# A change to a kernel

A Trainium2 kernel in raw Bass. Each change is traced through the code before it is run; then its result is given, and at the end why.

## The inputs

From the reference program:

~~~python
kernel_name = 'mk_decoder_preln_d4_seqx_r8_a0a6e4'
~~~

The reference program's inputs, by name, type and shape:

~~~text
x: float32 [16, 128, 128]
ctx_1024: float32 [16, 128, 128]
fside_SxS2_0: float32 [128, 128]
L0_attn_W_attn: float32 [128, 384]
L0_attn_W_proj: float32 [128, 128]
L0_xattn_ifgate_w: float32 [16, 384]
L0_xattn_ifgate_b: float32 [16]
L0_xattn_outnorm_w: float32 [128]
L0_ffn_w_gate: float32 [128, 8]
L0_ffn_w_noise: float32 [128, 8]
L0_ffn_Wd: float32 [8, 128, 64]
L0_ffn_bd: float32 [8, 64]
L0_ffn_Wu: float32 [8, 64, 128]
L0_ffn_bu: float32 [8, 128]
L1_attn_rotation_params: float32 [16, 8]
L1_attn_entangle_params: float32 [16, 8]
L1_xattn_ln_g: float32 [128]
L1_xattn_ln_b: float32 [128]
L1_xattn_cln_g: float32 [128]
L1_xattn_cln_b: float32 [128]
L1_xattn_Wq: float32 [128, 1024]
L1_xattn_Wkv: float32 [128, 128]
L1_xattn_Wo: float32 [1024, 128]
L1_xattn_Wff1: float32 [128, 1024]
L1_xattn_Wff2: float32 [512, 128]
L1_ffn_W1: float32 [512, 128]
L1_ffn_b1: float32 [512]
L1_ffn_W2: float32 [128, 512]
L1_ffn_b2: float32 [128]
L1_ffn_scale: float32 []
L2_attn_W_in: float32 [128, 512]
L2_attn_conv_w: float32 [256, 1, 4]
L2_attn_conv_b: float32 [256]
L2_attn_W_x: float32 [256, 96]
L2_attn_W_dt: float32 [64, 256]
L2_attn_b_dt: float32 [256]
L2_attn_A_log: float32 [256, 16]
L2_attn_D_param: float32 [256]
L2_attn_W_out: float32 [256, 128]
L2_xattn_W_q: float32 [128, 1024]
L2_xattn_W_k: float32 [128, 1024]
L2_xattn_W_v: float32 [128, 1024]
L2_xattn_W_out: float32 [1024, 128]
L2_xattn_b_out: float32 [128]
L2_ffn_w_gate: float32 [352, 128]
L2_ffn_w_up: float32 [352, 128]
L2_ffn_w_down: float32 [128, 352]
L3_attn_Wq: float32 [128, 512]
L3_attn_bq: float32 [512]
L3_attn_Wk: float32 [128, 512]
L3_attn_bk: float32 [512]
L3_attn_Wv: float32 [128, 512]
L3_attn_bv: float32 [512]
L3_attn_Wo: float32 [512, 128]
L3_attn_bo: float32 [128]
L3_attn_alpha: float32 [8, 64]
L3_attn_aug_param: float32 [1, 8, 64]
L3_attn_ln_scale: float32 [128]
L3_attn_ln_bias: float32 [128]
L3_xattn_w: float32 [1, 1, 128]
L3_xattn_u: float32 [1, 1, 128]
L3_ffn_gate_w: float32 [14, 128]
L3_ffn_w1: float32 [14, 128, 256]
L3_ffn_b1: float32 [14, 256]
L3_ffn_w2: float32 [14, 256, 128]
L3_ffn_b2: float32 [14, 128]
~~~

## The kernel

This version passes the check below. Parts that the changes do not touch are left out, as marked.

~~~python
from contextlib import ExitStack
import numpy as np
import concourse.bass as bass
from concourse import mybir
from concourse.alu_op_type import AluOpType as ALU
F32 = mybir.dt.float32
BF16 = mybir.dt.bfloat16
U32 = mybir.dt.uint32
I32 = mybir.dt.int32
ACT = mybir.ActivationFunctionType
AX = mybir.AxisListType
P = 128
NB = 16
D = 128
QUAD = 4
NQ = NB // QUAD
TOK = NB * P
QT = QUAD * P
FP4 = 16
FP4_LINKS = 8
NEG = -1.0e30
# ... lines 22 to 28 stand in the diff
    "l1_xattn": dict(ln_g=(128, 1), ln_b=(128, 1), cln_g=(128, 1), cln_b=(128, 1), wq=(128, 1024), wkk=(128, 128),
                     wv=(128, 64), wo=(128, 1024), wff1=(128, 1024), wff2=(128, 512)),
    "l1_ffn": dict(w1=(128, 512), b1=(128, 4), w2=(128, 512), b2=(1, 128), scale=(128, 1)),
    "l2_mamba": dict(w_in=(128, 512), conv_w=(128, 8), conv_b=(128, 2), w_x=(128, 256), w_bc=(128, 192), w_dt=(128, 256),
                     b_dt=(128, 2), a_log=(128, 32), d_skip=(128, 2), w_out=(128, 256)),
    "l2_xattn": dict(wq=(128, 1024), wk=(128, 1024), wv=(128, 1024), wo=(128, 1024), b_out=(1, 128), bias=(128, 128)),
    "l2_ffn": dict(wg=(128, 384), wu=(128, 384), wd=(128, 352)),
    "l3_attn": dict(wq=(128, 512), wk=(128, 512), wv=(128, 512), bq=(128, 4), bk=(128, 4), bv=(128, 4),
                    wo=(128, 512), bo=(1, 128), alpha=(128, 4), aug=(128, 4), ln_scale=(128, 128),
                    ln_bias=(128, 128), heads=(128, 32)),
    "l3_rwkv": dict(w=(128, 1), u=(128, 1)),
    "l3_moe": dict(gate=(128, 14), w1=(128, 3584), b1=(128, 28), w2=(128, 3584), b2=(14, 128)),
}
EARLY = ("l0_attn", "l0_mlstm", "l0_moe", "l1_attn", "l1_xattn", "l1_ffn")
def spans(group):
    at, out = 0, {}
    for name, (rows, cols) in LAYOUT[group].items():
# ... lines 46 to 49 left out
    _, lo, hi = spans(group)[0][name]
# ... lines 51 to 53 left out
def after(eng, sem, value):
    if whole(value) and value <= 0:
        return
    eng.wait_ge(sem, value)
def heads4(ap):
    return ap.rearrange("p (h k) -> p h k", h=4)
def along(ap, shape):
    return ap.unsqueeze(len(ap.shape)).broadcast_to(shape)
# ... lines 62 to 68 left out
class Scope:
    def __init__(self, nc, G, tag):
        self.nc, self.G, self.tag, self.stack, self.sems = nc, G, tag, ExitStack(), []
# ... lines 72 to 77 left out
    def sb(self, name, shape, dt=F32):
        return self.stack.enter_context(self.nc.sbuf_tensor(f"{self.tag}_{name}", shape, dt))
    def sem(self, name):
        handle = self.nc.alloc_semaphore(f"{self.tag}_{name}")
        self.sems.append(handle)
        return handle
    def block(self):
        return self.stack.enter_context(self.nc.Block())
# ... lines 86 to 93 left out
class Link:
    def __init__(self, eng, sem, base=0):
        self.eng, self.sem, self.base, self.n = eng, sem, base, 0
    def __call__(self, ins):
        self.n += 1
        ins.then_inc(self.sem, 1)
        self.eng.wait_ge(self.sem, self.base + self.n)
    def note(self, ins):
        self.n += 1
        ins.then_inc(self.sem, 1)
    def catch(self):
        self.eng.wait_ge(self.sem, self.base + self.n)
def row_stats(nc, s, src, eps, twice=False):
# ... lines 107 to 116 left out
    def stats_of(dve, half):
# ... lines 118 to 122 left out
        both, apart, spread, apart2 = (small[:, n, bs] for n in range(4))
# ... lines 124 to 150 left out
def layernorm(nc, G, tag, weights, src=None, outT=None, eps=1e-5, gT=None, bT=None, also=None, also_act=None,
# ... lines 152 to 154 left out
    first, G.started = not G.started, True
    spent, G.spent = G.spent, []
    for handle in G.cleared:
        nc.release_semaphore(handle)
    G.cleared = []
    with Scope(nc, G, f"ln_{tag}") as s:
        mean, rs, rstd, stats_of, rstd_of = row_stats(nc, s, src, eps, twice)
        normed, turned, stored = (s.sem(n) for n in ("normed", "turned", "stored"))
        block = s.block()
        @block.sync
        def _(sp):
            if fetch:
                for group in EARLY:
                    sp.wait_ge(G.loaded[group], 16)
                sp.dma_start(G.pack[fetch], G.aps[fetch]).then_inc(G.loaded[fetch], 16)
            clear_spent(nc, G, sp, spent)
            for group in (weights, *more) if weights else ():
                sp.wait_ge(G.loaded[group], 16)
# ... lines 173 to 192 left out
        def _(pool):
            for half in range(2):
                rstd_of(pool, half)
            if also_pool:
                also_pool(pool)
        @block.tensor
        def _(pe):
            if first:
                pe.wait_ge(G.loaded["const"], 16)
            for q in range(NQ):
                pe.wait_ge(normed, QUAD * (q + 1))
                for j in range(QUAD):
                    mm = nc.tensor.transpose(G.ps[:, q, j * P:(j + 1) * P], G.xn[:, q * QUAD + j, :], G.c["ident"])
                mm.then_inc(turned, 1)
        @block.scalar
        def _(act):
            if also_act:
                also_act(act)
            if weights and gT is not None:
                act.wait_ge(G.loaded[weights], 16)
            for q in range(NQ):
                act.wait_ge(turned, q + 1)
                dst, bank = outT[:, q * QUAD:(q + 1) * QUAD, :], heads4(G.ps[:, q, :])
                if gT is None:
                    nc.scalar.copy(dst, bank).then_inc(stored, 1)
                else:
                    nc.scalar.activation(dst, bank, ACT.Identity, bias=bT, scale=gT).then_inc(stored, 1)
class Heads:
    def __init__(self, tag, dv, narrow, v_cols, kvT, proj, end, reader, w, q_cols=P, k_cols=P, scale=None, q_scale=None,
                 b_out=None, mask=None, bias=None, on_keys=None):
        self.tag, self.dv, self.narrow = tag, dv, narrow
        self.q_cols, self.k_cols, self.v_cols, self.kvT = q_cols, k_cols, v_cols, kvT
        self.proj, self.end, self.reader, self.w = proj, end, reader, w
        self.scale, self.q_scale, self.b_out = scale, q_scale, b_out
        self.mask, self.bias, self.on_keys = mask, bias, on_keys
# ... lines 228 to 230 left out
    dv, narrow = cfg.dv, cfg.narrow
# ... lines 232 to 235 left out
        q_sb = s.sb("q", [P, 2, cfg.q_cols])
        k_sb = s.sb("k", [P, 2, cfg.k_cols])
        v_sb = s.sb("v", [P, 2, cfg.v_cols]) if cfg.v_cols else None
        src = s.sb("src", [P, 2, P])
        k_one = s.sb("k_one", [P, 2, 512]) if narrow else None
        biased = s.sb("biased", [P, 2, 512]) if cfg.bias else None
        probs = s.sb("probs", [P, 2, 512])
        probsT = s.sb("probsT", [P, 2, 512])
        neg_max = s.sb("neg_max", [P, 2, 4])
        row_sum = s.sb("row_sum", [P, 2, 16])
        recip = s.sb("recip", [P, 16])
# ... lines 247 to 251 left out
            oT = s.sb("oT", [P, 1, P])[:]
# ... lines 253 to 278 left out
        block = s.block()
# ... lines 280 to 299 left out
            def turn(u, hg):
                after(pe, exped, u + 1)
                after(pe, copied, u + 1 - len(T))
                for g in range(4):
                    mm = nc.tensor.transpose(of(T, hg)[:, g * P:(g + 1) * P],
                                             probs[:, hg % 2, g * P:(g + 1) * P], G.c["ident"])
                mm.then_inc(turned, 1)
# ... lines 307 to 410 left out
                copy = nc.scalar.copy if me == "A" else nc.vector.tensor_copy
# ... lines 412 to 415 left out
            copy = nc.scalar.copy if me == "A" else nc.vector.tensor_copy
# ... lines 417 to 536 left out
    def __init__(self, tag, kvT, w, proj, own_keys, b_out=None, bias=None):
        self.tag, self.kvT, self.w, self.proj, self.own_keys, self.b_out, self.bias = tag, kvT, w, proj, own_keys, b_out, bias
# ... lines 539 to 541 left out
def wide_attention(nc, G, cfg):
    U, DV = 4, 64
    T_LAG, V_LAG = 3, 4
    STEPS = NB * U
    SCALE = DV ** -0.5
    chunks = 8 if cfg.own_keys else 1
    n_proj = len(cfg.proj)
    with Scope(nc, G, cfg.tag) as s:
        q_sb = s.sb("q", [P, 2, 8, P])
        k_sb = s.sb("k", [P, 2, chunks, 2 * P])
        v_sb = s.sb("v", [P, 2, 1024 if cfg.own_keys else DV])
        biased = s.sb("biased", [P, 2, 512]) if cfg.bias else None
        probs = s.sb("probs", [P, 4, 4, P])
        probsT = s.sb("probsT", [P, 2, 4, P])
        neg_max = s.sb("neg_max", [P, 2, 4])
        row_sum = s.sb("row_sum", [P, 4, 4])
        recip = s.sb("recip", [P, 2, 4])
        oT = s.sb("oT", [P, 2, 8, P])
# ... lines 560 to 563 left out
        S_BANK, T_BANK, P_BANK, O_BANK, OUT_BANK = (0, 1), 2, (3, 6), (4, 5), 7
        names = [name for name, *_ in cfg.proj]
        N_Q, N_K, N_V = 2, sum(n[0] == "k" for n in names), sum(n[0] in "v" or n == "kv" for n in names)
        block = s.block()
# ... lines 568 to 581 left out
        def _(pe):
# ... lines 583 to 598 left out
            def scores(t):
# ... lines 600 to 612 left out
            def turn(t):
                pe.wait_ge(normed, t + 1)
                after(pe, copied, t)
                for g in range(4):
                    mm = nc.tensor.transpose(G.ps[:, T_BANK, g * P:(g + 1) * P], probs[:, t % 4, g, :], G.c["ident"])
                mm.then_inc(turned, 1)
            def times_v(t):
# ... lines 620 to 626 left out
                if cfg.own_keys:
                    for g in range(4):
                        rows, h = slice(DV * (g % 2), DV * (g % 2) + DV), wide_head(u, g)
# ... lines 630 to 636 left out
            def finish(b):
                pe.wait_ge(o_copied, 2 * (b + 1))
                after(pe, added, b)
                for c in range(8):
                    mm = nc.tensor.matmul(G.ps[:, OUT_BANK, 0:P], oT[:, b % 2, c, :], cfg.w["o"][:, c * P:(c + 1) * P],
                                          start=c == 0, stop=c == 7 and cfg.b_out is None)
                if cfg.b_out is not None:
                    mm = nc.tensor.matmul(G.ps[:, OUT_BANK, 0:P], G.c["ones_row"], cfg.b_out, start=False, stop=True)
                mm.then_inc(out_made, 1)
# ... lines 646 to 659 left out
        def take(eng, me, n, name, b):
# ... lines 661 to 663 left out
            copy = nc.scalar.copy if me == "A" else nc.vector.tensor_copy
# ... lines 665 to 670 left out
            if name == "kv":
                copy(k_sb[0:DV, b % 2, 0, 0:P], bank[0:DV, 0:P])
                copy(k_sb[DV:P, b % 2, 0, P:2 * P], bank[DV:P, 0:P]).then_inc(k_set, 1)
                copy(v_sb[:, b % 2, :], bank[:, P:P + DV]).then_inc(v_set, 1)
            elif name[0] == "v":
                c0 = 512 * int(name[1])
                copy(v_sb[:, b % 2, c0:c0 + 512], bank).then_inc(v_set, 1)
            elif name[0] == "q":
                c0 = 4 * int(name[1])
                nc.scalar.activation(q_sb[:, b % 2, c0:c0 + 4, :], heads4(bank), ACT.Copy, scale=SCALE).then_inc(q_set, 1)
            else:
                c0 = 4 * int(name[1])
                copy(k_sb[0:DV, b % 2, c0:c0 + 4, 0:P], heads4(bank[0:DV, :]))
                copy(k_sb[DV:P, b % 2, c0:c0 + 4, P:2 * P], heads4(bank[DV:P, :])).then_inc(k_set, 1)
        def take_o(eng, me, t):
            b, u = t // U, t % U
            half = u // 2
            eng.wait_ge(summed, t + 1)
            if b > 1:
                eng.wait_ge(out_made, b - 1)
            copy = nc.scalar.copy if me == "A" else nc.vector.tensor_copy
            copy(oT[:, b % 2, 4 * half:4 * half + 4, :], heads4(G.ps[:, O_BANK[half], :])).then_inc(o_copied, 1)
        @block.scalar
        def _(act):
            for n, name in enumerate(names):
                take(act, "A", n, name, 0)
            for t in range(STEPS + V_LAG + 1):
                if t < STEPS:
                    act.wait_ge(maxed, t + 1)
                    after(act, turned, t - 3)
                    values = biased[:, t % 2, :] if cfg.bias else G.ps[:, S_BANK[t % 2], :]
                    for g in range(4):
                        ins = nc.scalar.activation(probs[:, t % 4, g, :], values[:, g * P:(g + 1) * P], ACT.Exp,
                                                   bias=neg_max[:, t % 2, g:g + 1], accum_out=row_sum[:, t % 4, g:g + 1])
                    ins.then_inc(exped, 1)
# ... lines 706 to 711 left out
        def _(dve):
            nc.vector.memset(k_sb[:], 0.0).then_inc(padded, 1)
# ... lines 714 to 716 left out
            for t in range(STEPS + V_LAG + 2):
                if t < STEPS:
                    dve.wait_ge(scored, t + 1)
                    after(dve, exped, t - 1)
                    values = G.ps[:, S_BANK[t % 2], :]
                    if cfg.bias:
                        nc.vector.tensor_tensor(biased[:, t % 2, :], values, cfg.bias(t % U), ALU.add).then_inc(bias_added, 1)
                        dve.wait_ge(bias_added, t + 1)
                        values = biased[:, t % 2, :]
                    nc.vector.tensor_reduce(neg_max[:, t % 2, :], heads4(values), AX.X, ALU.max, negate=True).then_inc(maxed, 1)
                    for n, name, b in at_step(t):
                        take(dve, "V", n, name, b)
                if T_LAG <= t < STEPS + T_LAG:
                    v = t - T_LAG
                    dve.wait_ge(turned, v + 1)
                    after(dve, summed, v - 1)
                    nc.vector.tensor_copy(probsT[:, v % 2, :, :], heads4(G.ps[:, T_BANK, :])).then_inc(copied, 1)
                if 1 <= t < STEPS + 1:
                    v = t - 1
                    dve.wait_ge(exped, v + 1)
                    after(dve, normed, v - 1)
                    nc.vector.reciprocal(recip[:, v % 2, :], row_sum[:, v % 4, :]).then_inc(inverted, 1)
                v = t - V_LAG
                if not cfg.own_keys and 0 <= v < STEPS and v % 2 == 1:
                    take_o(dve, "V", v)
                if t >= V_LAG + U and (t - V_LAG - U) % U == 1:
                    b = (t - V_LAG - U) // U
                    dve.wait_ge(out_made, b + 1)
                    nc.vector.tensor_tensor(G.x[:, b, :], G.x[:, b, :], G.ps[:, OUT_BANK, 0:P], ALU.add).then_inc(added, 1)
        @block.gpsimd
        def _(pool):
            for t in range(STEPS):
# ... lines 749 to 761 stand in the diff
        q_scale = s.sb("q_scale", [P, 1])
        own = s.sem("own")
# ... lines 764 to 771 stand in the diff
        self.ew = s.sb("ew", [P, 1])
        self.keep = s.sb("keep", [P, QUAD, 2 + P])
        self.ek = s.sb("ek", [P, NB, 2 + P])
        self.ekv = s.sb("ekv", [P, NB, 2 + P])
        self.cur = s.sb("cur", [P, NB, P])
        self.cur_v = s.sb("cur_v", [P, NB, P])
        self.scans = [s.sb(f"scan{n}", [P, QUAD, 2 + P]) for n in range(4)]
        self.num = s.sb("num", [P, QUAD, P])
        self.den = s.sb("den", [P, QUAD, P])
        self.zeroed, self.exped, self.own, self.own_set, self.summed, self.den_set, self.num_set, self.inverted, self.used = (
            s.sem("wkv_" + n) for n in (
                "zeroed", "exped", "own", "own_set", "summed", "den_set", "num_set", "inverted", "used"))
    def exponentials(self, act):
        nc, G = self.nc, self.G
# ... lines 786 to 789 left out
        nc.scalar.activation(self.cur[:], G.ctxT[:], ACT.Exp, bias=self.w["u"]).then_inc(self.exped, 1)
    def earlier_values(self, pool):
        nc, G = self.nc, self.G
        for rows in (self.ek, self.ekv):
            nc.gpsimd.memset(rows[:, :, 0:1], 0.0)
            nc.gpsimd.memset(rows[:, :, 1 + P:2 + P], 0.0)
        pool.wait_ge(self.exped, 1)
# ... lines 797 to 799 left out
    def decay(self, pool):
# ... lines 801 to 806 left out
    def scan(self, dve, q):
# ... lines 808 to 816 left out
        for out, n in ((self.num, 0), (self.den, 1)):
            ins = nc.vector.tensor_tensor(out[:], scans[n][:, :, 0:P], scans[n + 2][:, :, 2:2 + P], ALU.add)
        ins.then_inc(self.summed, 1)
    def add_own(self, pool, q):
        nc, quad = self.nc, slice(q * QUAD, (q + 1) * QUAD)
        pool.wait_ge(self.summed, q + 1)
# ... lines 823 to 825 left out
    def invert(self, dve, q, j):
        dve.wait_ge(self.den_set, q + 1)
        self.nc.vector.reciprocal(self.den[:, j, :], self.den[:, j, :]).then_inc(self.inverted, 1)
    def divide(self, pool, q):
        pool.wait_ge(self.num_set, q + 1)
        pool.wait_ge(self.inverted, QUAD * (q + 1))
# ... lines 832 to 847 left out
def swiglu(nc, G, w, wkv):
    CH = 4
    with Scope(nc, G, "swiglu") as s:
        gate = s.sb("gate", [P, 2, QT])
        hidden = s.sb("hidden", [P, CH, QT])
        made, gated, multiplied, out_made, added = (s.sem(n) for n in ("made", "gated", "multiplied", "out_made", "added"))
        block = s.block()
# ... lines 855 to 879 left out
        def _(act):
            with act.Fori(0, NQ) as q:
                for c in range(CH):
                    act.wait_ge(made, CH * q + c + 1)
                    if c < 2:
                        act.wait_ge(multiplied, CH * q)
                    else:
                        act.wait_ge(multiplied, CH * q + c - 1)
                    nc.scalar.activation(gate[:, c % 2, :], G.ps[:, 2 * (c % 2), :], ACT.Silu).then_inc(gated, 1)
# ... lines 889 to 906 left out
        def _(pool):
            wkv.own_values(pool)
            for q in range(NQ):
                wkv.add_own(pool, q)
                wkv.divide(pool, q)
def l1_ffn(nc, G):
    w = G.w["l1_ffn"]
    K = 32
    layernorm(nc, G, "l1_ffn", "l1_ffn")
    with Scope(nc, G, "l1_ffn") as s:
# ... lines 917 to 923 left out
        zeroed, padded, shifted, staged, low1, low2, w1_set, w2_set, h_made, gelued, out_made, added = (
# ... lines 925 to 930 left out
        block = s.block()
        @block.sync
        def _(sp):
            sp.dma_start(moved[1:K, :, :], G.xn[0:K - 1, :, :]).then_inc(shifted, 16)
# ... lines 935 to 991 left out
                    nc.vector.scalar_tensor_tensor(w1[:, slot, :], G.ps[:, 0, :], w["scale"], w["w1"], ALU.mult,
                                                   ALU.add).then_inc(w1_set, 1)
                    dve.wait_ge(low2, b + 1)
                    after(dve, out_made, b - 1)
                    nc.vector.scalar_tensor_tensor(w2[:, slot, :], G.ps[:, 1, :], w["scale"], w["w2"], ALU.mult,
                                                   ALU.add).then_inc(w2_set, 1)
# ... lines 998 to 1008 left out
        def _(act):
            def body(i, k):
                b, slot = 2 * i + k, k % 2
                if whole(b) and b >= NB:
                    return
                act.wait_ge(h_made, b + 1)
                after(act, out_made, b - 1)
                for c in range(4):
                    ins = nc.scalar.activation(hT[:, slot, c * P:(c + 1) * P], G.ps[:, 2 + slot, c * P:(c + 1) * P],
                                               ACT.Gelu, bias=w["b1"][:, c:c + 1])
                ins.then_inc(gelued, 1)
            bodies(act, body)
# ... lines 1021 to 1023 left out
        bias = s.sb("bias", [P, 16, P])
# ... lines 1025 to 1027 left out
                nc.vector.tensor_scalar(bias[:, i, :], w["bias"], 2.0 ** -(wide_head(i // 4, i % 4) + 1), None, ALU.mult)\
# ... lines 1029 to 1059 left out
    E, CH = 8, 4
# ... lines 1061 to 1067 left out
        total = s.sb("total", [P, NB])
# ... lines 1069 to 1074 left out
         added) = (s.sem(n) for n in ("scored", "own", "padded", "shifted", "exped", "gates_set", "turned", "gatesT_set",
                                      "staged", "made", "relued", "multiplied", "out_made", "added"))
        block = s.block()
# ... lines 1078 to 1084 left out
                mm = nc.tensor.transpose(G.ps[0:E, 4 + b // 4, (b % 4) * P:(b % 4 + 1) * P], gates[:, b, :], G.c["ident"])
# ... lines 1086 to 1152 left out
        def _(pool):
            nc.gpsimd.memset(gatesT[:], 0.0).then_inc(padded, 1)
            nc.gpsimd.memset(gatesT_q[:], 0.0).then_inc(padded, 1)
            pool.wait_ge(gatesT_set, 1)
            with pool.Fori(0, NQ // 2) as i:
                for k in range(2):
                    q = 2 * i + k
                    pool.wait_ge(out_made, 2 * i)
                    nc.gpsimd.tensor_copy(gatesT_q[0:E, k, :].rearrange("p (b t) -> p b t", b=QUAD),
                                          gatesT[0:E, bass.ds(q * QUAD, QUAD), :]).then_inc(staged, 1)
def l0_mlstm(nc, G):
    w = G.w["l0_mlstm"]
    H, DH, CAP, EPS = 8, 16, 15.0, 5e-5
    W = DH + 1
# ... lines 1167 to 1169 left out
    with Scope(nc, G, "l0_mlstm") as s:
# ... lines 1171 to 1173 left out
        zeros = s.sb("zeros", [P, P])
# ... lines 1175 to 1186 left out
        decay = s.sb("decay", [P, 2, H, P])
# ... lines 1188 to 1197 left out
        E_BANK, S_BANK, O_BANK = (0, 1), (2, 3, 4, 5), (6, 7)
        block = s.block()
# ... lines 1200 to 1243 left out
            nc.tensor.transpose(G.ps[:, 6, 0:P], floor_row[:], G.c["ident"]).then_inc(cols_turned, 1)
# ... lines 1245 to 1323 left out
            nc.vector.tensor_scalar(bias15[:], w["bias"], 1.0 / CAP, None, ALU.mult)
# ... lines 1325 to 1328 left out
                link.note(nc.vector.tensor_scalar(minus[:, n, :], G.c["ident"][0:R3, 0:R3], -1.0, None, ALU.mult))
            link.catch()
            nc.vector.tensor_copy(thrice[:], G.c["ident"].rearrange("p (q k) -> p q k", q=NQ).unsqueeze(2)
                                  .broadcast_to([P, NQ, 3, 32])).then_inc(minus_set, 1)
# ... lines 1333 to 1347 left out
            def normalize(pair):
                dve.wait_ge(summed, 2 * (pair + 1))
                after(dve, added, pair - 1)
                sums = G.ps[:, O_BANK[pair % 2], 0:2 * H * W].rearrange("p (b h w) -> p b h w", b=2, w=W)
                link(nc.vector.tensor_reduce(den[:], sums[:, :, :, DH:W], AX.X, ALU.max, apply_absolute_value=True))
                link(nc.vector.scalar_tensor_tensor(den[:], den[:], EPS, floor_col[:, 2 * pair:2 * pair + 2, :], ALU.add, ALU.max))
                link(nc.vector.reciprocal(den[:], den[:]))
                nc.vector.tensor_tensor(hid[:, pair % 2, :, :, :], sums[:, :, :, 0:DH], along(den[:], [P, 2, H, DH]), ALU.mult)\
                  .then_inc(o_read, 1)
# ... lines 1357 to 1395 left out
def l2_mamba(nc, G):
    w = G.w["l2_mamba"]
    NS, TAPS = 16, 4
    M = 2 * NS
# ... lines 1400 to 1407 left out
    with Scope(nc, G, "l2_mamba") as s:
# ... lines 1409 to 1439 left out
        B_BANK, C_BANK, DA_BANK, SUM_BANK, X_BANK = 0, 1, (2, 3), (4, 5), (6, 7)
        XD_BANK, DT_BANK, OUT_BANK, BC_BANK = 6, 6, 6, 7
        block = s.block()
        bank4 = lambda n: heads4(G.ps[:, n, :])
        flat = lambda a: a.rearrange("p b t -> p (b t)")
        at = lambda t: (t // NS, t % NS)
# ... lines 1446 to 1509 left out
                nc.tensor.matmul(G.ps[:, SUM_BANK[half], :], G.c["ident"], hc[:, t % 4, half, :], start=False,
                                 stop=n == NS - 1).then_inc((sum0, sum1)[half], 1)
# ... lines 1512 to 1726 left out
            def add(q):
                dve.wait_ge(out_made, q + 1)
                x = G.x[:, q * QUAD:(q + 1) * QUAD, :]
                nc.vector.tensor_tensor(x, x, bank4(OUT_BANK), ALU.add).then_inc(added, 1)
            for half in range(2):
                nc.vector.tensor_scalar(skip[:, half, :], G.c["ident"], w["d_skip"][:, half:half + 1], None, ALU.mult)
# ... lines 1733 to 1750 left out
                link.note(nc.vector.tensor_scalar(minus[:, n, :], G.c["ident"][0:3 * M, 0:3 * M], -1.0, None, ALU.mult))
# ... lines 1752 to 1822 left out
    scale, inverse = (m[:, 0:n] for m in small)
    blocks = lambda a: a.rearrange("p (n k) -> p n k", k=FP4)
    link(v.tensor_reduce(scale, src, AX.X, ALU.max, apply_absolute_value=True))
# ... lines 1826 to 1853 left out
        block = s.block()
# ... lines 1855 to 1901 left out
                    mm = nc.tensor.transpose(G.ps[:, 0, j * P:(j + 1) * P], xq[:, j, :], G.c["ident"])
# ... lines 1903 to 1914 left out
                def turn(j):
                    pe.wait_ge(h_copied, QUAD * q + max(j - 1, 0))
                    for c, (lo, rows) in enumerate(CH):
                        mm = nc.tensor.transpose(G.ps[0:rows, (5, 7)[j % 2], c * P:(c + 1) * P], hid[:, j, lo:lo + rows],
                                                 G.c["ident"])
                    mm.then_inc(h_turned, 1)
# ... lines 1921 to 1968 left out
def l3_attn(nc, G):
    w = G.w["l3_attn"]
    H, DH, CH = 8, 64, 4
    layernorm(nc, G, "l3_attn", "l3_attn")
    with Scope(nc, G, "l3_attn") as s:
        decay = s.sb("decay", [P, CH])
# ... lines 1975 to 1977 left out
        q_sb = s.sb("q", [P, CH, QT])
        qk = s.sb("qk", [P, CH, QT])
# ... lines 1980 to 2000 left out
        Q_BANK, K_BANK, S_BANK, T_BANK, V_BANK, P_BANK, O_BANK = (0, 1), (2, 3), 4, 5, (6, 4), (7, 5), 3
# ... lines 2002 to 2013 left out
            def project(q, js):
                pe.wait_ge(o_set, CH * (q + 1))
                after(pe, out_copied, q)
                for j in js:
                    for c in range(CH):
                        nc.tensor.matmul(G.ps[:, O_BANK, j * P:(j + 1) * P], o[:, c, j * P:(j + 1) * P],
                                         w["wo"][:, c * D:(c + 1) * D], start=c == 0, stop=False)
                    mm = nc.tensor.matmul(G.ps[:, O_BANK, j * P:(j + 1) * P], G.c["ones_row"], w["bo"], start=False, stop=True)
                if QUAD - 1 in js:
                    mm.then_inc(out_made, 1)
# ... lines 2024 to 2138 left out
            def add(link, q):
                dve.wait_ge(rstd, q + 1)
                for j in range(QUAD):
                    link.note(nc.vector.tensor_scalar(out[:, j, :], out[:, j, :], mean[:, j:j + 1], rs[:, j:j + 1],
                                                      ALU.subtract, ALU.mult))
                link.catch()
                link(nc.vector.tensor_tensor(out[:], out[:], w["ln_scale"].unsqueeze(1).broadcast_to([P, QUAD, D]), ALU.mult))
                link(nc.vector.tensor_tensor(out[:], out[:], w["ln_bias"].unsqueeze(1).broadcast_to([P, QUAD, D]), ALU.add))
                x = G.x[:, bass.ds(q * QUAD, QUAD), :]
                nc.vector.tensor_tensor(x, x, out[:], ALU.add).then_inc(added, 1)
# ... lines 2149 to 2192 left out
        def _(pool):
            nc.gpsimd.memset(neg_half[:], -0.5).then_inc(exponent, 1)
            pool.wait_ge(exponent, 1)
            with pool.Fori(0, NQ) as q:
                pool.wait_ge(var_ready, q + 1)
                nc.gpsimd.tensor_tensor(rs, ve, neg_half[:], ALU.pow).then_inc(rstd, 1)
# ... lines 2199 to 2223 left out
        def _(pool):
            for half in range(2):
                rstd_of(pool, half)
        @block.tensor
        def _(pe):
            for q in range(NQ):
                for j in range(QUAD):
                    mm = nc.tensor.transpose(G.ps[:, q, j * P:(j + 1) * P], G.wkv[:, q * QUAD + j, :], G.c["ident"])
                mm.then_inc(turned, 1)
        @block.scalar
        def _(act):
            for b in range(NB):
                if b % HALF == 0:
                    act.wait_ge(shifted, 1 + b // HALF)
                nc.scalar.activation(r[:, b, :], G.x[:, b, :], ACT.Sigmoid, bias=shift[:, b:b + 1], scale=rs[:, b:b + 1])\
                  .then_inc(r_set, 1)
def l3_moe(nc, G):
# ... lines 2241 to 2243 left out
    with Scope(nc, G, "l3_moe") as s:
# ... lines 2245 to 2306 left out
        def _(pool):
            pool.wait_ge(gatesT_set, 1)
            with pool.Fori(0, NQ) as q:
                pool.wait_ge(bias_made, q)
                nc.gpsimd.tensor_copy(gates_one[:], gatesT[:, bass.ds(q * QUAD, QUAD), :]).then_inc(gated_copied, 1)
        @block.scalar
        def _(act):
# ... lines 2314 to 2318 left out
            with act.Fori(0, NQ) as q:
                for e in range(E):
                    act.wait_ge(h_made, E * q + e + 1)
                    act.wait_ge(y_made, E * q + max(e - 1, 0))
                    for c in range(CH):
                        ins = nc.scalar.activation(hidden[:, e % 2, c, :], G.ps[:, 2 * (e % 2) + c, :], ACT.Gelu,
                                                   bias=w["b1"][:, e * CH + c:e * CH + c + 1])
# ... lines 2326 to 2365 left out
    def _(sp):
        half = NB // 2
        for n in range(2):
            sp.dma_start(G.x[:, n * half:(n + 1) * half, :], aps["x"][:, n * half:(n + 1) * half, :])\
              .then_inc(G.loaded[f"x{n}"], 16)
        for group in LAYOUT:
            if group == "l3_moe":
                continue
            sp.dma_start(G.pack[group], aps[group]).then_inc(G.loaded[group], 16)
            if group == "l0_attn":
                sp.dma_start(G.ctxT[:], aps["ctxT"]).then_inc(G.loaded["ctxT"], 16)
                sp.dma_start(G.ctx1[:], aps["ctx1"]).then_inc(G.loaded["ctx1"], 16)
# ... lines 2378 to 2384 left out
def store(nc, G, out):
    with Scope(nc, G, "store") as s:
        stored = s.sem("stored")
        block = s.block()
        @block.sync
        def _(sp):
            sp.dma_start(out, G.x[:]).then_inc(stored, 16)
            sp.wait_ge(stored, 16)
# ... lines 2393 to 2396 left out
def program(nc, aps, out, sublayers=None):
    stack = ExitStack()
    with stack:
        G = State()
        def sb(name, shape, dt=F32):
            return stack.enter_context(nc.sbuf_tensor(name, shape, dt))
# ... lines 2403 to 2417 left out
        at = 0
        for group in LAYOUT:
            cols, total = spans(group)
# ... lines 2421 to 2437 left out
def constants():
# ... lines 2439 to 2443 left out
    decay = np.where(back >= 0, values[np.clip(back, 0, P - 1)], 0.0)
    later = np.where(back >= 0, 0.0, NEG)
    heads = np.repeat(np.eye(16), 8, axis=0)
    heads16 = np.repeat(np.eye(8), 16, axis=0) / 4.0
    sel_e = np.repeat(np.eye(8), 64, axis=1)
    pairs = np.zeros((P, 8))
    pairs[2 + 2 * np.arange(8), np.arange(8)] = 1.0
    return dict(ident=np.eye(P), mask_qk=later, mask_kq=later.T, decay=decay.T, heads=heads, heads16=heads16, sel_e=sel_e,
                pairs=pairs, rows3=np.tile(np.eye(32), (4, 1)) * (np.arange(P)[:, None] < 96), pair16=np.tile(np.repeat(np.eye(2), 16, axis=0), (4, 1)) / 4.0)
def by_rows(w, rows=P):
    n = w.shape[0] // rows
    return w.reshape(n, rows, -1).transpose(1, 0, 2).reshape(rows, -1)
def by_feature(v, rows=P):
    return v.reshape(-1, rows).T
def heads_of_64(w):
# ... lines 2459 to 2470 stand in the diff
    L["l0_moe"] = dict(wg=a["L0_ffn_w_gate"], wd=a["L0_ffn_Wd"].transpose(1, 0, 2).reshape(D, 512),
                       bd=by_feature(a["L0_ffn_bd"]), wu=by_rows(a["L0_ffn_Wu"].reshape(512, D)), bu=a["L0_ffn_bu"])
    L["l1_attn"] = dict(rot=a["L1_attn_rotation_params"].reshape(D, 1), ent=a["L1_attn_entangle_params"].reshape(D, 1))
    wkv = a["L1_xattn_Wkv"]
    L["l1_xattn"] = dict(ln_g=by_feature(a["L1_xattn_ln_g"]), ln_b=by_feature(a["L1_xattn_ln_b"]),
                         cln_g=by_feature(a["L1_xattn_cln_g"]), cln_b=by_feature(a["L1_xattn_cln_b"]),
                         wq=heads_of_64(a["L1_xattn_Wq"]), wkk=np.tile(wkv[:, :64], (1, 2)), wv=wkv[:, 64:],
                         wo=rows_of_64(a["L1_xattn_Wo"]), wff1=a["L1_xattn_Wff1"], wff2=by_rows(a["L1_xattn_Wff2"]))
    L["l1_ffn"] = dict(w1=a["L1_ffn_W1"].T, b1=by_feature(a["L1_ffn_b1"]), w2=by_rows(a["L1_ffn_W2"].T),
                       b2=a["L1_ffn_b2"][None, :], scale=np.broadcast_to(a["L1_ffn_scale"], (P, 1)))
    L["l2_mamba"] = dict(w_in=a["L2_attn_W_in"], conv_w=by_rows(a["L2_attn_conv_w"].reshape(2 * P, 4)),
                         conv_b=by_feature(a["L2_attn_conv_b"]), w_x=by_rows(bc_first(a["L2_attn_W_x"])),
                         w_bc=by_rows(np.tile(a["L2_attn_W_x"][:, 64:], (1, 3))),
                         w_dt=np.concatenate([np.zeros_like(a["L2_attn_W_dt"]), a["L2_attn_W_dt"]]),
                         b_dt=by_feature(a["L2_attn_b_dt"]), a_log=by_rows(a["L2_attn_A_log"]),
                         d_skip=by_feature(a["L2_attn_D_param"]), w_out=by_rows(a["L2_attn_W_out"]))
    L["l2_xattn"] = dict(wq=heads_of_64(a["L2_xattn_W_q"]), wk=heads_of_64(a["L2_xattn_W_k"]), wv=a["L2_xattn_W_v"],
                         wo=rows_of_64(a["L2_xattn_W_out"]), b_out=a["L2_xattn_b_out"][None, :], bias=a["fside_SxS2_0"])
    rows352 = lambda m: by_rows(np.concatenate([m, np.zeros((384 - 352, D), m.dtype)]))
    L["l2_ffn"] = dict(wg=rows352(a["L2_ffn_w_gate"]), wu=rows352(a["L2_ffn_w_up"]), wd=a["L2_ffn_w_down"])
    heads = np.zeros((P, 4, 8))
# ... lines 2492 to 2494 left out
    L["l3_attn"] = dict(wq=a["L3_attn_Wq"], wk=a["L3_attn_Wk"], wv=a["L3_attn_Wv"], bq=b("bq"), bk=b("bk"), bv=b("bv"),
                        wo=by_rows(a["L3_attn_Wo"]), bo=a["L3_attn_bo"][None, :], alpha=b("alpha"), aug=b("aug_param"),
# ... lines 2497 to 2502 left out
def packed(group, arrays):
    cols, total = spans(group)
# ... lines 2505 to 2528 left out
~~~

## The check

Each version is built for the chip and then run in the instruction-level simulator with its race detector on. The run must end, and the outputs must be finite and agree with the reference within bounds. A version can fail by a data race, a semaphore race, a deadlock, NaN or inf, wrong values, a read of memory that it has not written, or a refusal by the build. The simulator fills memory that was never written with NaN and refuses most reads of bytes that still belong to an earlier tile. The race detector takes semaphore waits and drains, with what follows from them, as order. Queue order serves between TensorE's matmuls and transposes, except in the row-tile case below; on another engine it does not order a compute instruction's write after an earlier compute instruction's read, whatever the distance. It also counts as data races, when nothing orders them, two engines on one PSUM bank and 32-partition quadrant, reads included; two matmuls from different row tiles of one tiling mode into one bank and quadrant; and two Pool instructions in which different Q7 cores both read or both write the same 16 partitions, the cores being counted from each operand's start partition. A wait on an engine's compute instruction covers its earlier compute instructions. Most reads of SBUF or PSUM bytes last written under another tensor's name are refused, padding included.

## Change 1, to the kernel above

~~~diff
--- before.py
+++ after.py
@@ -22,7 +22,7 @@
 LAYOUT = {
     "const": dict(ident=(128, 128), mask_qk=(128, 128), mask_kq=(128, 128), decay=(128, 128),
                   heads=(128, 16), heads16=(128, 8), sel_e=(8, 512), pairs=(128, 8), rows3=(128, 32), pair16=(128, 2)),
-    "l0_attn": dict(wq=(128, 128), wk=(128, 128), wv=(128, 128), wo=(128, 128)),
+    "l0_attn": dict(wq=(128, 128), wk=(128, 128), wv=(128, 128), wo=(128, 512)),
     "l0_mlstm": dict(wg=(128, 48), bias=(128, 2), gain=(128, 128)),
     "l0_moe": dict(wg=(128, 8), wd=(128, 512), bd=(128, 4), wu=(128, 512), bu=(8, 128)),
     "l1_attn": dict(rot=(128, 1), ent=(128, 1)),
@@ -749,13 +749,235 @@
                 pool.wait_ge(inverted, t + 1)
                 nc.gpsimd.tensor_tensor(probs[:, t % 4, :, :], probs[:, t % 4, :, :], along(recip[:, t % 2, :], [P, 4, P]), ALU.mult)\
                   .then_inc(normed, 1)
+def narrow_attention(nc, G, tag, w=None, q_scale=None):
+    H, DH, U, VP = 16, 8, 2, 32
+    SCALE = DH ** -0.5
+    STEPS = NB * U
+    projected = w is not None
+    ON_ACT = 2
+    T_LAG = 3 if projected else 2
+    V_LAG = T_LAG + 1
+    with Scope(nc, G, tag) as s:
+        q_sb = s.sb("q", [P, 2, P])
+        k_sb = s.sb("k", [P, 2, P]) if projected else None
+        v_sb = s.sb("v", [P, 2, H, VP])
+        k_one = s.sb("k_one", [P, 2, 4, P])
+        probs = s.sb("probs", [P, 4, 8, P])
+        probsT = s.sb("probsT", [P, 2, 8, P])
+        neg_max = s.sb("neg_max", [P, 2, 8])
+        row_sum = s.sb("row_sum", [P, 2, 8])
+        row_recip = s.sb("row_recip", [P, 2, 8])
+        recip = s.sb("recip", [P, 2, H])
+        o_sb = s.sb("o", [P, 2, H, DH])
+        oT = s.sb("oT", [P, 2, 4, P])
+        mask4 = s.sb("mask4", [P, 4])
+        (masked, p_made, p_taken, q_set, v_set, k_ready, scored, maxed, exped, row_summed, row_inverted, evened, turned, copied, summed,
+         o_copied, o_turned, inverted, normed, out_made, added) = (s.sem(n) for n in (
+             "masked", "p_made", "p_taken", "q_set", "v_set", "k_ready", "scored", "maxed", "exped", "row_summed", "row_inverted",
+             "evened", "turned", "copied", "summed", "o_copied", "o_turned", "inverted", "normed", "out_made", "added"))
+        O_BANK, X_BANK = 6, 7
+        Q, K, V, E = (slice(n * P, (n + 1) * P) for n in range(4))
+        block = s.block()
+        at = lambda t: (t // U, t % U)
+        s_bank = lambda t: 2 * (t % 2)
+        S_of = lambda t: G.ps[:, s_bank(t):s_bank(t) + 2, :].rearrange("p b n -> p (b n)")
+        T_all = G.ps[:, 4:6, :].rearrange("p b n -> p (b n)")
+        O_of = lambda s_: G.ps[:, O_BANK, 2 * s_ * P:2 * (s_ + 1) * P].rearrange("p (i q) -> p i q", i=2)
+        by_head = lambda a, h: a.rearrange("p (h k) -> p h k", h=h)
+        @block.tensor
+        def _(pe):
+            def project(b):
+                after(pe, p_taken, b)
+                tokens = G.xnT[:, b, :]
+                nc.tensor.matmul(G.ps[:, X_BANK, Q], w["wq"], tokens, start=True, stop=True)
+                nc.tensor.matmul(G.ps[:, X_BANK, K], w["wk"], tokens, start=True, stop=True)
+                nc.tensor.matmul(G.ps[:, X_BANK, V], tokens, w["wv"], start=True, stop=True).then_inc(p_made, 1)
+            def scores(t):
+                b, s_ = at(t)
+                if s_ == 0:
+                    pe.wait_ge(k_ready, b + 1)
+                    pe.wait_ge(q_set, b + 1)
+                after(pe, exped, t - 1)
+                if projected:
+                    for n in range(2):
+                        nc.tensor.matmul(G.ps[:, s_bank(t) + n, :], G.ident_bf[:], G.mask_qk_bf[:].unsqueeze(1).broadcast_to([P, 4, P]),
+                                         start=True, stop=False, skip_group_check=True)
+                for n in range(2):
+                    rows = slice(64 * s_ + 32 * n, 64 * s_ + 32 * n + 32)
+                    mm = nc.tensor.matmul(G.ps[:, s_bank(t) + n, :], q_sb[rows, b % 2, :], k_one[rows, b % 2, :, :],
+                                          start=not projected, stop=True, skip_group_check=True)
+                mm.then_inc(scored, 1)
+            def turn(t):
+                if projected:
+                    pe.wait_ge(evened, t + 1)
+                else:
+                    pe.wait_ge(exped, t + 1)
+                after(pe, copied, t)
+                for g in range(8):
+                    mm = nc.tensor.transpose(T_all[:, g * P:(g + 1) * P], probs[:, t % 4, g, :], G.c["ident"])
+                mm.then_inc(turned, 1)
+            def times_v(t):
+                b, s_ = at(t)
+                pe.wait_ge(copied, t + 1)
+                if s_ == 0:
+                    if projected:
+                        pe.wait_ge(p_taken, b + 1)
+                    else:
+                        pe.wait_ge(v_set, b + 1)
+                after(pe, o_copied, t - 1)
+                for g in range(8):
+                    h, j = 8 * s_ + g, g % 4
+                    mm = nc.tensor.matmul(O_of(s_)[VP * j:VP * (j + 1), g // 4, :], v_sb[:, b % 2, h, :], probsT[:, t % 2, g, :],
+                                          start=True, stop=True, skip_group_check=True)
+                mm.then_inc(summed, 1)
+            def finish(b):
+                pe.wait_ge(o_copied, U * (b + 1))
+                if projected:
+                    after(pe, added, b)
+                    for i in range(4):
+                        mm = nc.tensor.matmul(G.ps[:, X_BANK, E], oT[:, b % 2, i, :], w["wo"][:, i * P:(i + 1) * P],
+                                              start=i == 0, stop=i == 3, skip_group_check=True)
+                    mm.then_inc(out_made, 1)
+                else:
+                    after(pe, normed, b)
+                    for i in range(4):
+                        mm = nc.tensor.transpose(G.ps[:, X_BANK, i * P:(i + 1) * P], oT[:, b % 2, i, :], G.c["ident"])
+                    mm.then_inc(o_turned, 1)
+            if projected:
+                project(0)
+                pe.wait_ge(p_taken, 1)
+            else:
+                pe.wait_ge(masked, 2)
+            for t in range(STEPS + V_LAG + 2):
+                b, s_ = at(t)
+                if t < STEPS:
+                    scores(t)
+                if projected and s_ == 0 and b + 1 < NB:
+                    project(b + 1)
+                if T_LAG <= t < STEPS + T_LAG:
+                    turn(t - T_LAG)
+                if V_LAG <= t < STEPS + V_LAG:
+                    times_v(t - V_LAG)
+                v = t - V_LAG - 1
+                if 0 <= v < STEPS and v % U == U - 1:
+                    finish(v // U)
+        @block.scalar
+        def _(act):
+            def take(b):
+                act.wait_ge(p_made, b + 1)
+                after(act, scored, U * (b - 1))
+                after(act, k_ready, b - 1)
+                nc.scalar.copy(k_sb[:, b % 2, :], G.ps[:, X_BANK, K])
+                nc.scalar.activation(q_sb[:, b % 2, :], G.ps[:, X_BANK, Q], ACT.Copy, scale=SCALE).then_inc(q_set, 1)
+                after(act, summed, U * (b - 1))
+                nc.scalar.copy(v_sb[:, b % 2, :, 0:DH], by_head(G.ps[:, X_BANK, V], H)).then_inc(p_taken, 1)
+            def take_o(t):
+                b, s_ = at(t)
+                act.wait_ge(summed, t + 1)
+                if projected:
+                    after(act, out_made, b - 1)
+                else:
+                    after(act, o_turned, b - 1)
+                nc.scalar.copy(oT[:, b % 2, 2 * s_:2 * s_ + 2, :], O_of(s_)).then_inc(o_copied, 1)
+            if projected:
+                act.wait_ge(masked, 2)
+                take(0)
+            for t in range(STEPS + V_LAG + 1):
+                b, s_ = at(t)
+                if t < STEPS:
+                    act.wait_ge(maxed, t + 1)
+                    after(act, turned, t - 3)
+                    if projected:
+                        after(act, row_inverted, t - 1)
+                    for g in range(8):
+                        total = row_sum[:, t % 2, g:g + 1] if projected and g < ON_ACT else None
+                        ins = nc.scalar.activation(probs[:, t % 4, g, :], S_of(t)[:, g * P:(g + 1) * P], ACT.Exp,
+                                                   bias=neg_max[:, t % 2, g:g + 1], accum_out=total)
+                    ins.then_inc(exped, 1)
+                if projected and s_ == 0 and b + 1 < NB:
+                    take(b + 1)
+                if V_LAG <= t < STEPS + V_LAG:
+                    take_o(t - V_LAG)
+        @block.vector
+        def _(dve):
+            def sums(t):
+                dve.wait_ge(exped, t + 1)
+                nc.vector.tensor_reduce(row_sum[:, t % 2, ON_ACT:], probs[:, t % 4, ON_ACT:, :], AX.X, ALU.add).then_inc(row_summed, 1)
+                dve.wait_ge(row_summed, t + 1)
+                after(dve, evened, t - 1)
+                nc.vector.reciprocal(row_recip[:, t % 2, :], row_sum[:, t % 2, :]).then_inc(row_inverted, 1)
+            def normalize(b):
+                out = by_head(G.ps[:, X_BANK, :], H)
+                dve.wait_ge(o_turned, b + 1)
+                nc.vector.reciprocal(recip[:, b % 2, :], out[:, :, DH]).then_inc(inverted, 1)
+                dve.wait_ge(inverted, b + 1)
+                nc.vector.tensor_tensor(o_sb[:, b % 2, :, :], out[:, :, 0:DH], along(recip[:, b % 2, :], [P, H, DH]), ALU.mult)\
+                  .then_inc(normed, 1)
+                dve.wait_ge(normed, b + 1)
+                nc.vector.tensor_tensor(G.x[:, b, :], G.x[:, b, :], o_sb[:, b % 2, :, :].rearrange("p h d -> p (h d)"), ALU.add)\
+                  .then_inc(added, 1)
+            def add(b):
+                dve.wait_ge(out_made, b + 1)
+                nc.vector.tensor_tensor(G.x[:, b, :], G.x[:, b, :], G.ps[:, X_BANK, E], ALU.add).then_inc(added, 1)
+            heads = G.c["heads"].rearrange("p (r i) -> p i r", r=4)
+            nc.vector.tensor_reduce(mask4[:], heads, AX.X, ALU.max).then_inc(masked, 1)
+            nc.vector.memset(v_sb[:, :, :, DH:VP], 0.0).then_inc(masked, 1)
+            if not projected:
+                dve.wait_ge(masked, 2)
+                nc.vector.memset(v_sb[:, :, :, DH:DH + 1], 1.0).then_inc(masked, 1)
+            for t in range(STEPS + V_LAG + 2):
+                b, s_ = at(t)
+                if t < STEPS:
+                    dve.wait_ge(scored, t + 1)
+                    after(dve, exped, t - 1)
+                    nc.vector.tensor_reduce(neg_max[:, t % 2, :], by_head(S_of(t), 8), AX.X, ALU.max, negate=True).then_inc(maxed, 1)
+                if projected and 1 <= t < STEPS + 1:
+                    sums(t - 1)
+                if T_LAG <= t < STEPS + T_LAG:
+                    v = t - T_LAG
+                    dve.wait_ge(turned, v + 1)
+                    after(dve, summed, v - 1)
+                    if projected:
+                        nc.vector.tensor_tensor(probsT[:, v % 2, :, :], by_head(T_all, 8),
+                                                G.c["decay"].unsqueeze(1).broadcast_to([P, 8, P]), ALU.mult).then_inc(copied, 1)
+                    else:
+                        nc.vector.tensor_copy(probsT[:, v % 2, :, :], by_head(T_all, 8)).then_inc(copied, 1)
+                v = t - V_LAG - 1
+                if 0 <= v < STEPS and v % U == U - 1:
+                    if projected:
+                        add(v // U)
+                    else:
+                        normalize(v // U)
+        @block.gpsimd
+        def _(pool):
+            def keys(b):
+                if projected:
+                    pool.wait_ge(q_set, b + 1)
+                    source = k_sb[:, b % 2, :]
+                else:
+                    source = G.xnT[:, b, :]
+                after(pool, scored, U * (b - 1))
+                if not projected:
+                    nc.gpsimd.tensor_tensor(q_sb[:, b % 2, :], source, q_scale.broadcast_to([P, P]), ALU.mult).then_inc(q_set, 1)
+                nc.gpsimd.tensor_tensor(k_one[:, b % 2, :, :], source.unsqueeze(1).broadcast_to([P, 4, P]),
+                                        along(mask4[:], [P, 4, P]), ALU.mult).then_inc(k_ready, 1)
+                if not projected:
+                    after(pool, summed, U * (b - 1))
+                    nc.gpsimd.tensor_copy(v_sb[:, b % 2, :, 0:DH], by_head(G.xn[:, b, :], H)).then_inc(v_set, 1)
+            pool.wait_ge(masked, 2 if projected else 3)
+            keys(0)
+            for t in range(STEPS + 1):
+                b, s_ = at(t)
+                if projected and t > 0:
+                    v = t - 1
+                    pool.wait_ge(row_inverted, v + 1)
+                    part = probs[:, v % 4, :, :]
+                    nc.gpsimd.tensor_tensor(part, part, along(row_recip[:, v % 2, :], [P, 8, P]), ALU.mult).then_inc(evened, 1)
+                if s_ == 0 and b + 1 < NB:
+                    keys(b + 1)
 def l0_attn(nc, G):
     layernorm(nc, G, "l0_attn", "l0_attn")
-    w = G.w["l0_attn"]
-    attention(nc, G, Heads(
-        tag="l0_attn", dv=8, narrow=True, v_cols=P, kvT=G.xnT, proj=[("qk", 0, 2), ("v", 2, 2)], end=[("t0", 3, 0), ("p", 3, 2)],
-        reader=dict(qk="A", v="A", t0="A", p="V"), w=dict(q=w["wq"], k=w["wk"], v=w["wv"], o=w["wo"]), scale=8 ** -0.5,
-        mask=G.mask_qk_bf[:].unsqueeze(1).broadcast_to([P, 4, P]), on_keys=G.c["decay"]))
+    narrow_attention(nc, G, "l0_attn", w=G.w["l0_attn"])
 def l1_attn(nc, G):
     w = G.w["l1_attn"]
     with Scope(nc, G, "l1_attn_in") as s:
@@ -764,8 +986,7 @@
         def prepare(dve):
             nc.vector.scalar_tensor_tensor(q_scale[:], w["rot"], 8 ** -0.5, w["ent"], ALU.mult, ALU.mult).then_inc(own, 1)
         layernorm(nc, G, "l1_attn", "l1_attn", also=prepare)
-        attention(nc, G, Heads(tag="l1_attn", dv=8, narrow=True, v_cols=0, kvT=G.xnT, proj=[], end=[], reader={}, w={},
-                               q_scale=q_scale[:]))
+        narrow_attention(nc, G, "l1_attn", q_scale=q_scale[:])
 class Wkv:
     def __init__(self, nc, G, s):
         self.nc, self.G, self.w = nc, G, G.w["l3_rwkv"]
@@ -2459,12 +2680,16 @@
     return w.reshape(-1, 2, 2, 4, 64).transpose(0, 1, 3, 2, 4).reshape(-1, 1024)
 def rows_of_64(w):
     return by_rows(w.reshape(2, 2, 4, 64, -1).transpose(0, 2, 1, 3, 4).reshape(1024, -1))
+def rows_in_quadrants(w):
+    spread = np.zeros((4, 4, 32, w.shape[1]))
+    spread[:, :, :8] = w.reshape(4, 4, 8, -1)
+    return by_rows(spread.reshape(512, -1))
 def bc_first(w):
     return np.concatenate([w[:, 64:], np.zeros_like(w[:, 64:]), w[:, :64]], axis=1)
 def laid_out(a):
     wa = a["L0_attn_W_attn"]
     L = {"const": constants()}
-    L["l0_attn"] = dict(wq=wa[:, :128], wk=wa[:, 128:256], wv=wa[:, 256:], wo=a["L0_attn_W_proj"])
+    L["l0_attn"] = dict(wq=wa[:, :128], wk=wa[:, 128:256], wv=wa[:, 256:], wo=rows_in_quadrants(a["L0_attn_W_proj"]))
     gates = a["L0_xattn_ifgate_w"]
     L["l0_mlstm"] = dict(wg=by_rows(gates.T), bias=np.tile(a["L0_xattn_ifgate_b"].reshape(2, 8), (1, NB)).T,
                          gain=np.broadcast_to(a["L0_xattn_outnorm_w"], (P, D)))
~~~

### Trace

1. Hunks, in order.
   - `LAYOUT["l0_attn"]["wo"]` grows from 128 to 512 columns.
   - New `narrow_attention`: scores use banks 0 to 3, transposes banks 4 and 5 (`T_all`), the value products bank 6 (`O_BANK`), and projections or results bank 7 (`X_BANK`). It adds 21 semaphores and tiles including `v_sb`, `k_one`, `probs` (4 slots) and `oT`.
   - `l0_attn` calls it with `w` (projected); `l1_attn` calls it with `q_scale`.
   - `rows_in_quadrants` spreads `wo` to match.

2. Head layout. `heads` is viewed as `"p (r i) -> p i r"` and reduced by max, so `mask4[p, i]` is 1 where the head of row p is 4r+i. `scores(t)` takes rows `64*s_+32*n`, quadrant 2s_+n, so column group g=4n+i is head 8s_+g. `times_v` uses `h = 8*s_+g`, output rows 32j with j=g%4, column half g//4. `take_o` stores to `oT` chunk 2s_+n. `rows_in_quadrants` reshapes to (4, 4, 8, cols), so chunk a, rows 32j to 32j+7, is head 4a+j. These agree, and rows 8 to 31 meet zeros on both sides.

3. Legality. Each score or mask matmul writes 512 fp32 columns, one 2 KiB bank. The `times_v` output is 32 partitions at 0/32/64/96. Pool operands are all SBUF. Two row tiles in one `scores` go to different banks, `s_bank(t)+n`. Is `v_sb` initialised? The vector block sets `DH:VP` with `masked`, and ACT or Pool fills `0:DH` before the product. No refusal appears here. The total SBUF size cannot be formed from the printed lines.

4. First trips of the projected loop, where T_LAG=3, V_LAG=4, U=2. PE prologue: `project(0)`, then `pe.wait_ge(p_taken, 1)`. ACT prologue: `take(0)`; its `after(act, summed, U * (b - 1))` has value -2 and returns at once, so `p_taken` becomes 1.
   - PE t=0: `scores(0)`, then `project(1)` waits `p_taken >= 1`, met.
   - ACT t=0: exp(0), then `take(1)`; its summed value is 0, so there is no wait. `p_taken` becomes 2.
   - PE t=1: `scores(1)`.
   - PE t=2: `scores(2)` waits `exped >= 1`, then `project(2)` waits `p_taken >= 2`, met; `p_made` becomes 3.
   - ACT t=1: exp(1).
   - ACT t=2: exp(2), then `take(2)`, because b=1 and `take(b + 1)`.

5. Question: can `take(2)` finish? It waits `p_made >= 3`, met, `scored >= 2`, met, and `k_ready >= 1`, met. It writes k and q and `q_set` becomes 3. Then comes `after(act, summed, U * (b - 1))` with b=2, so `summed >= 2`. Only `times_v` increments `summed`, once per call, so this needs `times_v(0)` and `times_v(1)`. PE issues `times_v(t - V_LAG)`, so those stand in its iterations 4 and 5.

6. Can PE reach iteration 5?
   - At t=3, `scores(3)` waits `exped >= 2`, met. `turn(0)` waits `evened >= 1`: Pool needs `row_inverted >= 1`, given by DVE `sums(0)` after exp(0), so it is met.
   - At t=4, `scores(4)` waits `k_ready >= 3`. Pool's `keys(2)` needs `q_set >= 3`, already given, and `scored >= 2`, so it is met. It also waits `exped >= 3`, which is exp(2), before `take(2)` on ACT, so met.
   - Next in the same iteration, s_ is 0 and b is 2, so `project(3)` runs before `turn(1)` and `times_v(0)`. Its first line is `after(pe, p_taken, b)`, that is `p_taken >= 3`.
   - `p_taken` stands at 2. Its third increment rides on the `v_sb` copy in `take(2)`, behind `summed >= 2`.

7. Is there another way out of the cycle? ACT stops in `take(2)` at `summed >= 2` with summed at 0. PE stops in `project(3)` at `p_taken >= 3` with 2. No other line increments either semaphore: `summed` only in `times_v`, `p_taken` only in `take`. Pool and DVE cannot help; DVE runs out at `exped` or `scored`. The loops are fully unrolled with whole-number bounds, so `after` really emits both waits. The cycle holds on every schedule. Generally, `take(b+1)` wants `times_v(2b-1)` from PE iteration 2b+3, while `project(b+2)` in iteration 2b+2 wants that take.

8. The unprojected form, for comparison. `keys(2)` on Pool waits `summed >= 2` after `k_ready` is given. With V_LAG=3, `times_v(1)` is at PE t=4, and the next need for keys is `scores(6)`, for `keys(3)`. That path does not close on itself.

9. Bank 6. `times_v(v)` waits `after(pe, o_copied, t - 1)`, which covers `take_o(v-2)` only. `take_o(v-1)` may still read the other half of bank 6 while PE writes it. PE's `scores(v+4)` covers only exp(v+2), before that read on ACT, so nothing orders them. The Trainium skill's page on PSUM counts such a pair on one bank and quadrant as a collision even at disjoint columns. This is a second fault, but in `l0_attn` its first candidate is `times_v(1)`, never issued.

10. Bank 7, projected: `finish(0)` at PE t=6 writes columns E while `take(4)` may read V, also unordered. It too lies beyond the stall. Before the stall, bank 7 sees only `project` against `take`, ordered by `p_made` and `p_taken`. Banks 0 to 3 are held by `scored`, `maxed` and `exped`. Banks 4 and 5 are held by `turned` and `copied`.

11. Ranking. The wait cycle between `take(2)` and `project(3)` is certain and is met in the first sublayer, before any bank 6 or late bank 7 conflict can execute. The forecast is a deadlock, with the PSUM bank conflict as the alternative if ordering were judged ahead of progress.

Verdict before the run: it deadlocks (chance of passing: 2 in 100).

### Result

The version deadlocked.

~~~text
DeadlockException: Deadlock detected!
simulate(): machine quiescent with 20 timeline(s) still parked — deadlock:
  Core 0: PE waits for ACT, ACT waits for PE.
  The program has branches, so an instruction said to be still to come may never run.
  Core 0: PE is stuck at I-264 (Matmult, kernel.py:792): l0_attn_p_taken (Sem127) is 2 and must be >= 3. ACT I-1260 (TensorCopy, kernel.py:873) would add 1, but ACT is stuck at it; 13 more instructions would add to it.
  Core 0: ACT is stuck at I-1260 (TensorCopy, kernel.py:873): l0_attn_summed (Sem139) is 0 and must be >= 2. PE I-286 (Matmult, kernel.py:830) would add 1, but comes 20 instructions after I-264, where PE is stuck; 31 more instructions would add to it.
  Core 0: SP is stuck at I-2268 (EventSemaphore, just before kernel.py:91): barrier_Pool_Activation_PE_DVE_SP_release (Sem
~~~

## Trying a fix

Steps 5 to 7 name it: PE at `l0_attn_p_taken` 2 of 3, ACT at `l0_attn_summed` 0 of 2; the message is cut at SP. `take` needs four `v_sb` slots so it never wants future products. Steps 9 and 10 need exclusive bank 6 and bank 7 turns.

~~~diff
--- before.py
+++ after.py
@@ -761,5 +761,5 @@
         q_sb = s.sb("q", [P, 2, P])
         k_sb = s.sb("k", [P, 2, P]) if projected else None
-        v_sb = s.sb("v", [P, 2, H, VP])
+        v_sb = s.sb("v", [P, 4, H, VP])
         k_one = s.sb("k_one", [P, 2, 4, P])
         probs = s.sb("probs", [P, 4, 8, P])
@@ -789,4 +789,5 @@
             def project(b):
                 after(pe, p_taken, b)
+                after(pe, added, b - 4)
                 tokens = G.xnT[:, b, :]
                 nc.tensor.matmul(G.ps[:, X_BANK, Q], w["wq"], tokens, start=True, stop=True)
@@ -825,8 +826,8 @@
                     else:
                         pe.wait_ge(v_set, b + 1)
-                after(pe, o_copied, t - 1)
+                after(pe, o_copied, t)
                 for g in range(8):
                     h, j = 8 * s_ + g, g % 4
-                    mm = nc.tensor.matmul(O_of(s_)[VP * j:VP * (j + 1), g // 4, :], v_sb[:, b % 2, h, :], probsT[:, t % 2, g, :],
+                    mm = nc.tensor.matmul(O_of(s_)[VP * j:VP * (j + 1), g // 4, :], v_sb[:, b % 4, h, :], probsT[:, t % 2, g, :],
                                           start=True, stop=True, skip_group_check=True)
                 mm.then_inc(summed, 1)
@@ -835,4 +836,5 @@
                 if projected:
                     after(pe, added, b)
+                    pe.wait_ge(p_taken, min(b + 5, NB))
                     for i in range(4):
                         mm = nc.tensor.matmul(G.ps[:, X_BANK, E], oT[:, b % 2, i, :], w["wo"][:, i * P:(i + 1) * P],
@@ -870,6 +872,6 @@
                 nc.scalar.copy(k_sb[:, b % 2, :], G.ps[:, X_BANK, K])
                 nc.scalar.activation(q_sb[:, b % 2, :], G.ps[:, X_BANK, Q], ACT.Copy, scale=SCALE).then_inc(q_set, 1)
-                after(act, summed, U * (b - 1))
-                nc.scalar.copy(v_sb[:, b % 2, :, 0:DH], by_head(G.ps[:, X_BANK, V], H)).then_inc(p_taken, 1)
+                after(act, summed, U * (b - 3))
+                nc.scalar.copy(v_sb[:, b % 4, :, 0:DH], by_head(G.ps[:, X_BANK, V], H)).then_inc(p_taken, 1)
             def take_o(t):
                 b, s_ = at(t)
@@ -963,6 +965,6 @@
                                         along(mask4[:], [P, 4, P]), ALU.mult).then_inc(k_ready, 1)
                 if not projected:
-                    after(pool, summed, U * (b - 1))
-                    nc.gpsimd.tensor_copy(v_sb[:, b % 2, :, 0:DH], by_head(G.xn[:, b, :], H)).then_inc(v_set, 1)
+                    after(pool, summed, U * (b - 3))
+                    nc.gpsimd.tensor_copy(v_sb[:, b % 4, :, 0:DH], by_head(G.xn[:, b, :], H)).then_inc(v_set, 1)
             pool.wait_ge(masked, 2 if projected else 3)
             keys(0)
~~~

`take(b + 1)` now wants `times_v(2b - 5)`, already issued in PE iteration 2b-1, so neither `project(b + 2)` nor the new `p_taken` wait in `finish(b - 3)` closes a cycle. `times_v(t)` follows `take_o(t - 1)`, and bank 7 passes in turn between projection, take, finish and add. The extra slots cost 4 KiB per partition, which should fit beside what `wide_attention` takes. Left-out lines and an unseen race are the remaining risk. Chance of passing: 84 in 100.

The patched version passed the check.

The run confirms that the wait cycle is gone and that the patched `narrow_attention` ends without a counted race; the patched version was not run on a chip. The patch cures the fault. It gives up overlap: the halves of bank 6 no longer let `times_v` run beside the previous `take_o`, and bank 7 serves one user at a time. No run tested the slots, the bank 6 wait or the two bank 7 waits alone.

## Why change 1 failed

The deciding rule comes from the code: two in-order instruction streams each wait for an increment that stands behind the other's wait. A chip would hang too, because these are real semaphore waits that nothing else satisfies. Before the change, `l0_attn` called `attention`, so none of these slots and waits existed. With four slots, `U * (b - 3)` is exactly the last reader's count for the slot that `take(b)` refills.

The trace in hindsight. The forecast was right. Steps 5 to 7 decided it. The space total in step 3 could not be formed, and the body of `whole` behind step 7 is left out; the message confirms the waits. The bank 6 fault of step 9 stands in the failing code: `after(pe, o_copied, t - 1)` leaves `take_o(t-1)` uncovered. The patched version has `after(pe, o_copied, t)`. The bank 7 overlap of step 10 is closed there by `pe.wait_ge(p_taken, min(b + 5, NB))`, and `after(pe, added, b - 4)` keeps the next projection behind the read by `add`. Neither conflict was shown by a run, since the stall comes first.

To carry over. When a software-pipelined loop reuses a buffer slot, compare the place in the consumer engine's stream at which it frees the slot with the place at which it first waits for the refill or for something that follows the refill. The order inside one iteration counts too. If the wait comes earlier, as with two value slots at V_LAG 4, the loop deadlocks.
